# A change to a kernel

A Trainium2 kernel in raw Bass. Each change is traced through the code before it is run; then its result is given, and at the end why.

## The inputs

The reference program's inputs, by name, type and shape:

~~~text
L0_attn_x: float32 [2, 4096, 256]
L0_attn_time_mix_r: float32 [1, 1, 256]
L0_attn_time_mix_k: float32 [1, 1, 256]
L0_attn_time_mix_v: float32 [1, 1, 256]
L0_attn_W_r: float32 [256, 256]
L0_attn_W_k: float32 [256, 256]
L0_attn_W_v: float32 [256, 256]
L0_attn_W_o: float32 [256, 256]
L0_attn_time_decay: float32 [16, 16]
L0_attn_time_first: float32 [16, 16]
L0_attn_ln_gamma: float32 [256]
L0_attn_ln_beta: float32 [256]
L0_ffn_wqkv: float32 [2, 256, 1536]
L0_ffn_q_scale: float32 [2, 64]
L0_ffn_k_scale: float32 [2, 64]
L0_ffn_wo: float32 [2, 512, 256]
L0_ffn_ln_g: float32 [2, 256]
L0_ffn_ln_b: float32 [2, 256]
L0_ffn_w1: float32 [2, 256, 1364]
L0_ffn_b1: float32 [2, 1364]
L0_ffn_w2: float32 [2, 682, 256]
L0_ffn_b2: float32 [2, 256]
~~~

## The kernel

This version passes the check below. Parts that the changes do not touch are left out, as marked.

~~~python
from contextlib import ExitStack
import numpy as np
import concourse.bass as bass
from concourse import mybir
F32 = mybir.dt.float32
F32R = mybir.dt.float32r
ALU = mybir.AluOpType
ACT = mybir.ActivationFunctionType
AX_X = mybir.AxisListType.X
NB = 2
T = 4096
NWIN = T // 128
NG = NB * NWIN
C = 256
CH = 256
NCH = T // CH
HID = 682
TAIL = HID - 5 * 128
LOW = -1.0e38
MASKED = -1.0e30
EPS_W = 1e-8
EPS_LN = 1e-5
VEC = {"mix_r": 0, "mix_k": 2, "mix_v": 4, "decay": 6, "first": 8, "gamma": 10, "beta": 12,
       "lg": 14, "lb": 18, "b1a": 22, "b1g": 34}
NVEC = 46
class Queues:
    def __init__(self, nc, ctx):
        self.nc, self.ctx = nc, ctx
        self.sems, self.count = {}, {}
        self.q = {"pe": [], "act": [], "dve": [], "pool": [], "sp": []}
    def op(self, eng, fn, waits=(), sig=None, by=1):
        mark = None
        if sig is not None:
            if sig not in self.sems:
                self.sems[sig] = self.ctx.enter_context(self.nc.semaphore(sig))
                self.count[sig] = 0
            self.count[sig] += by
            mark = (sig, self.count[sig])
        self.q[eng].append((fn, [w for w in waits if w is not None], sig, by))
        return mark
    def run(self, eng, e):
        seen = {}
        for fn, waits, sig, by in self.q[eng]:
            for s, v in waits:
                if seen.get(s, 0) < v:
                    e.wait_ge(self.sems[s], v)
                    seen[s] = v
            if fn is None:
                continue
            ins = fn(e)
            if sig is not None:
                ins.then_inc(self.sems[sig], by)
def build(nc, x, wrkvo, wqkv, wo, w1, w2, b2, vec, qsk, tab, ident_d, grp_d, mask_d, out):
    ctx = ExitStack()
    with ctx:
        Q = Queues(nc, ctx)
        op = Q.op
        rwkv_d = nc.dram_tensor("rwkv_scratch", (NB, 2, 128, T), F32, kind="Internal").ap()
        x1_d = nc.dram_tensor("x1_scratch", (NB, T, C), F32, kind="Internal").ap()
        y_d = nc.dram_tensor("y_scratch", (NB, T, C), F32, kind="Internal").ap()
        def sb(name, shape, c=ctx, dt=F32):
            return c.enter_context(nc.sbuf_tensor(name, [128] + shape, dt))
        def pair(name, shape):
            return [sb(name + p, shape, dt=F32R) for p in "hl"]
        def weight_scratch(name, shape):
            return [nc.dram_tensor(name + p, tuple([128] + shape), F32, kind="Internal").ap() for p in "hl"]
# ... lines 67 to 70 left out
        PS = ctx.enter_context(nc.psum_tensor("ps", [128, 8, 512], F32))
# ... lines 72 to 74 left out
        WQ = pair("WQ", [2, 1536])
        WO = pair("WO", [4, 256])
# ... lines 77 to 84 left out
        def V(name, i):
            return vecs[:, VEC[name] + i:VEC[name] + i + 1]
        def dma(dst, src, waits, sig):
            return op("sp", lambda e: e.dma_start(dst, src), waits, sig, 16)
# ... lines 89 to 91 left out
        MH = op("pool", lambda e: e.memset(mhalf[:, :], -0.5), [], "mh")
        def inv_sqrt(ap, src, sig):
            w = ap.shape[-1]
            return op("pool", lambda e: e.tensor_tensor(ap, ap, mhalf[:, 0:w], ALU.pow), [src, MH], sig)
        EPSM = op("dve", lambda e: e.memset(epsw[:, :], EPS_W), [], "cst")
        m = op("act", lambda e: e.activation(wdec[:, :], vecs[:, VEC["decay"]:VEC["decay"] + 2], ACT.Exp),
               [LD0], "wdec_e")
        m = op("dve", lambda e: e.tensor_scalar(wdec[:, :], wdec[:, :], -1.0, None, ALU.mult), [m, LD0], "wdec")
        WU = op("dve", lambda e: e.tensor_tensor(wu[:, :], wdec[:, :], vecs[:, VEC["first"]:VEC["first"] + 2],
                                                 ALU.add), [m], "wdec")
        held = [[] for _ in range(8)]
        turn = [0]
        def bank():
            b = turn[0] % 8
            turn[0] += 1
            free, held[b] = held[b], None
            return b, list(free)
        def before(name, n, *rest):
            return M[(name, n, *rest)] if n >= 0 else None
        with ExitStack() as c1:
# ... lines 112 to 118 left out
            sg = sb("sg", [8, 2, CH], c1)
            mS = sb("mS", [4, 2, CH + 1], c1)
            bS = sb("bS", [3, 2, CH + 1], c1)
            aS = sb("aS", [2, 2, CH + 1], c1)
            Bc = sb("Bc", [NB, 2], c1)
            q1 = sb("q1", [2, 2, CH], c1)
            km = sb("km", [2, 2, CH], c1)
            BS = sb("BS", [2, 2, CH], c1)
            q2 = sb("q2", [2, CH], c1)
            f = sb("f", [2, 4, 2, CH], c1)
            n2 = sb("n2", [2, 2, CH], c1)
            num = sb("num", [2, 2, CH], c1)
            den = sb("den", [2, 2, CH], c1)
            rw = sb("rw", [2, 2, CH], c1)
# ... lines 133 to 140 left out
            LDW = dma(Wp1[:, :, :, :].rearrange("p m k n -> p (m k) n"),
                      wrkvo[0:3].rearrange("m (k p) n -> p (m k) n", p=128), [], "ldw")
            for m_, name in enumerate(("mix_r", "mix_k", "mix_v")):
                for c in range(2):
                    w = op("dve", lambda e, m_=m_, c=c, name=name: e.tensor_scalar(
                        Wc[:, m_, c, :], Wp1[:, m_, c, :], V(name, c), None, ALU.mult), [LDW, LD0], "wmix")
                    WMIX = op("dve", lambda e, m_=m_, c=c: e.tensor_tensor(
                        Wp1[:, m_, c, :], Wp1[:, m_, c, :], Wc[:, m_, c, :], ALU.subtract), [w], "wmix")
            op("dve", lambda e: e.memset(xT[:, :, :, 0:1], 0.0), [], "cst")
            op("dve", lambda e: e.memset(mS[:, :, :, 0:1], LOW), [], "cst")
            op("dve", lambda e: e.memset(aS[:, :, :, 0:1], 0.0), [], "cst")
            op("dve", lambda e: e.memset(Bc[:, :, :], 0.0), [], "cst")
            CST = op("dve", lambda e: e.memset(bS[:, :, :, 0:1], LOW), [], "cst")
            M = {}
            chunks = [(b, j) for j in range(NCH) for b in range(NB)]
            N = len(chunks)
            def load_chunk(n):
                b, j = chunks[n]
                M["ldx", n] = dma(xc[:, n % 4, :, :],
                                  x[b, j * CH:(j + 1) * CH, :].rearrange("(w p) c -> p w c", p=128),
                                  [before("xtr", n - 4)], f"ldx{n % 4}")
            def r_stats(n):
                p = n % 2
                for w in range(2):
                    s = op("dve", lambda e, w=w: e.bn_stats(mvs[:, p, w, :], xc[:, n % 4, w, :]),
                           [M["ldx", n], before("xn", n - 2)], "a_st")
                    g = op("dve", lambda e, w=w: e.bn_aggr(mva[:, p, w, :], mvs[:, p, w, :]), [s], "a_ag")
                r = op("dve", lambda e: e.tensor_scalar(rsd[:, p, :], mva[:, p, :, 1], EPS_LN, None, ALU.add),
                       [g], "a_rs")
                M["rsd", n] = inv_sqrt(rsd[:, p, :], r, "a_rq")
            def r_norm(n):
                p = n % 2
                for w in range(2):
                    M["xn", n] = op("dve", lambda e, w=w: e.tensor_scalar(
                        xc[:, n % 4, w, :], xc[:, n % 4, w, :], mva[:, p, w, 0:1], rsd[:, p, w:w + 1],
                        ALU.subtract, ALU.mult), [M["rsd", n]], "xn")
            def r_turn(n):
                p = n % 2
                k, free = bank()
# ... lines 180 to 185 left out
                last = None
                used = before("rkv", n - 2, 2)
                if n >= 2:
                    last = op("act", lambda e: e.activation(xT[:, p, :, 0:1], xT[:, p, :, CH:CH + 1], ACT.Copy),
                              [used, M["xT", n - 2]], "xTc")
                M["xT", n] = op("act", lambda e: e.activation(
                    xT[:, p, :, 1:CH + 1], PS[:, k, :].rearrange("p (c t) -> p c t", c=2), ACT.Copy),
                    [M["xtr", n], last, used, CST], "xT")
                held[k] = [M["xT", n]]
            def r_rkv(n):
                p = n % 2
                for i, (wsel, dst, fn, R, last) in enumerate(((1, kS, ACT.Copy, 6, "q2"), (2, vS, ACT.Copy, 7, "n2"),
                                                              (0, sg, ACT.Sigmoid, 8, "ns"))):
                    k, free = bank()
                    for g in range(2):
                        for c in range(2):
                            for a, W in enumerate((Wp1, Wc)):
                                M["rkv", n, i] = op("pe", lambda e, g=g, c=c, a=a, W=W, k=k, wsel=wsel: e.matmul(
                                    PS[:, k, g * 256:(g + 1) * 256], W[:, wsel, c, g * 128:(g + 1) * 128],
                                    xT[:, p, c, a:a + CH], start=(c + a == 0), stop=(c + a == 2)),
                                    [M["xT", n], WMIX] + free, "rkv" if (g, c, a) == (1, 1, 1) else None)
                    ws = [M["rkv", n, i], before(last, n - R)] + ([before("evv", n - R)] if i == 1 else [])
                    M["ev", n, i] = op("act", lambda e, k=k, dst=dst, fn=fn, R=R: e.activation(
                        dst[:, n % R, :, :], PS[:, k, :].rearrange("p (g t) -> p g t", g=2), fn), ws, "ev")
                    held[k] = [M["ev", n, i]]
            def r_max(n):
                s, p = n % 4, n % 2
                c = None
                if n >= 2:
                    c = op("dve", lambda e: e.tensor_copy(mS[:, s, :, 0:1], mS[:, (n - 2) % 4, :, CH:CH + 1]),
                           [M["msc", n - 2], before("q1", n - 4)], "msc0")
                for g in range(2):
                    M["msc", n] = op("dve", lambda e, g=g: e.tensor_tensor_scan(
                        mS[:, s, g, 1:CH + 1], wdec[:, g:g + 1].broadcast_to([128, CH]), kS[:, n % 6, g, :],
                        mS[:, s, g, 0:1], ALU.add, ALU.max), [M["ev", n, 0], c, WU, CST, before("bS", n - 4)], "msc")
                for g in range(2):
                    M["q1", n] = op("dve", lambda e, g=g: e.scalar_tensor_tensor(
                        out=q1[:, p, g, :], in0=mS[:, s, g, 0:CH], scalar=wdec[:, g:g + 1], in1=mS[:, s, g, 1:CH + 1],
                        op0=ALU.add, op1=ALU.subtract), [M["msc", n], before("bsc", n - 2)], "q1")
                M["km", n] = op("pool", lambda e: e.tensor_tensor(km[:, p, :, :], kS[:, n % 6, :, :],
                                                                  mS[:, s, :, 1:CH + 1], ALU.subtract),
                                [M["msc", n], before("bsc", n - 2)], "km")
            def r_weights(n):
                p = n % 2
                M["ec", n] = op("act", lambda e: e.activation(q1[:, p, :, :], q1[:, p, :, :], ACT.Exp),
                                [M["q1", n]], "ec")
                M["ed", n] = op("act", lambda e: e.activation(km[:, p, :, :], km[:, p, :, :], ACT.Exp),
                                [M["km", n]], "ed")
            def r_sum(n):
                b, p = chunks[n][0], n % 2
                for g in range(2):
                    M["bsc", n] = op("dve", lambda e, g=g: e.tensor_tensor_scan(
                        BS[:, p, g, :], q1[:, p, g, :], km[:, p, g, :], Bc[:, b, g:g + 1], ALU.mult, ALU.add),
                        [M["ec", n], M["ed", n], before("Bc", n - 2), before("bS", n - 2), CST], "bsc")
                M["Bc", n] = op("dve", lambda e: e.tensor_copy(Bc[:, b, :], BS[:, p, :, CH - 1]), [M["bsc", n]], "Bc")
            def r_log(n):
                p, s = n % 2, n % 3
                M["lB", n] = op("act", lambda e: e.activation(BS[:, p, :, :], BS[:, p, :, :], ACT.Ln,
                                                              bias=epsw[:, 0:1]), [M["Bc", n], EPSM], "lB")
                c = None
                if n >= 2:
                    c = op("pool", lambda e: e.tensor_copy(bS[:, s, :, 0:1], bS[:, (n - 2) % 3, :, CH:CH + 1]),
                           [M["bS", n - 2], before("q2", n - 3)], "bSc")
                M["bS", n] = op("pool", lambda e: e.tensor_tensor(bS[:, s, :, 1:CH + 1], mS[:, n % 4, :, 1:CH + 1],
                                                                  BS[:, p, :, :], ALU.add),
                                [M["lB", n], c, before("q2", n - 3), CST], "bS")
            def r_q(n):
                s, p = n % 3, n % 2
                for g in range(2):
                    M["q2", n] = op("dve", lambda e, g=g: e.scalar_tensor_tensor(
                        out=q2[:, g, :], in0=bS[:, s, g, 0:CH], scalar=wdec[:, g:g + 1], in1=kS[:, n % 6, g, :],
                        op0=ALU.add, op1=ALU.subtract), [M["bS", n], before("f", n - 1, 2)], "q2")
                used = [M["q2", n], before("dn", n - 2), before("n1", n - 2)]
                for i, o in ((1, ALU.max), (0, ALU.min)):
                    M["f", n, i] = op("dve", lambda e, i=i, o=o: e.tensor_scalar(f[:, p, i, :, :], q2[:, :, :], 0.0,
                                                                                 None, o), used, "f")
                for i, o in ((3, ALU.max), (2, ALU.min)):
                    for g in range(2):
                        M["f", n, i] = op("dve", lambda e, i=i, g=g, o=o: e.tensor_scalar(
                            f[:, p, i, g, :], q2[:, g, :], wu[:, g:g + 1], 0.0, ALU.subtract, o), used, "f")
            def r_exps(n):
                p = n % 2
                for i, sc_ in ((1, -1.0), (3, -1.0), (0, 1.0), (2, 1.0)):
                    M["xe", n, i] = op("act", lambda e, i=i, sc_=sc_: e.activation(
                        f[:, p, i, :, :], f[:, p, i, :, :], ACT.Exp, scale=sc_), [M["f", n, i]], "xe")
                M["evv", n] = op("pool", lambda e: e.tensor_tensor(f[:, p, 1, :, :], f[:, p, 1, :, :],
                                                                   vS[:, n % 7, :, :], ALU.mult), [M["xe", n, 1]], "evv")
                M["n2", n] = op("pool", lambda e: e.tensor_tensor(n2[:, p, :, :], f[:, p, 3, :, :], vS[:, n % 7, :, :],
                                                                  ALU.mult), [M["xe", n, 3], before("num", n - 2)], "n2")
            def r_acc(n):
                p = n % 2
                c = None
                if n >= 2:
                    c = op("dve", lambda e: e.tensor_copy(aS[:, p, :, 0:1], aS[:, p, :, CH:CH + 1]),
                           [M["asc", n - 2], M["n1", n - 2]], "asc0")
                for g in range(2):
                    M["asc", n] = op("dve", lambda e, g=g: e.tensor_tensor_scan(
                        aS[:, p, g, 1:CH + 1], f[:, p, 0, g, :], f[:, p, 1, g, :], aS[:, p, g, 0:1], ALU.mult, ALU.add),
                        [M["xe", n, 0], M["evv", n], c, CST], "asc")
                M["dn", n] = op("dve", lambda e: e.scalar_tensor_tensor(
                    out=den[:, p, :, :], in0=f[:, p, 2, :, :], scalar=epsw[:, 0:1], in1=f[:, p, 3, :, :],
                    op0=ALU.add, op1=ALU.add), [M["xe", n, 2], M["xe", n, 3], EPSM, before("rw", n - 2)], "dn")
                M["n1", n] = op("dve", lambda e: e.tensor_tensor(num[:, p, :, :], f[:, p, 2, :, :], aS[:, p, :, 0:CH],
                                                                 ALU.mult),
                                [M["xe", n, 2], M["asc", n], before("rw", n - 2)], "n1")
                M["num", n] = op("dve", lambda e: e.tensor_tensor(num[:, p, :, :], num[:, p, :, :], n2[:, p, :, :],
                                                                  ALU.add), [M["n1", n], M["n2", n]], "num")
            def r_logden(n):
                p = n % 2
                M["ld", n] = op("act", lambda e: e.activation(den[:, p, :, :], den[:, p, :, :], ACT.Ln), [M["dn", n]],
                                "ld")
            def r_recip(n):
                p = n % 2
                M["rd", n] = op("act", lambda e: e.activation(den[:, p, :, :], den[:, p, :, :], ACT.Exp, scale=-1.0),
                                [M["ld", n]], "rd")
            def r_gate(n):
                p = n % 2
                M["ns", n] = op("pool", lambda e: e.tensor_tensor(num[:, p, :, :], num[:, p, :, :], sg[:, n % 8, :, :],
                                                                  ALU.mult), [M["num", n], M["ev", n, 2]], "ns")
            def r_out(n):
                b, j = chunks[n]
                p = n % 2
                M["rw", n] = op("dve", lambda e: e.tensor_tensor(rw[:, p, :, :], num[:, p, :, :], den[:, p, :, :],
                                                                 ALU.mult),
                                [M["ns", n], M["rd", n], before("str", n - 2), before("bst", n - 2)], "rw")
                for g in range(2):
                    M["bst", n] = op("dve", lambda e, g=g: e.bn_stats(bst[:, b, g, j, :], rw[:, p, g, :]),
                                     [M["rw", n]], "bst")
                M["str", n] = dma(rwkv_d[b, :, :, j * CH:(j + 1) * CH].rearrange("g p t -> p g t"), rw[:, p, :, :],
                                  [M["rw", n]], f"str{p}")
            def weight_pieces(l):
                w = w1[l].rearrange("(k p) n -> p k n", p=128)
                A, tl = slice(0, 128), slice(0, TAIL)
                ps = [(WQ, lambda t, k=k, o=o: t[:, k, o:o + 768], A, 768,
                       [(A, 0, 768, wqkv[l, k * 128:(k + 1) * 128, o:o + 768], 0)])
                      for k in range(2) for o in (0, 768)]
                ps += [(WO, lambda t, k=k: t[:, k:k + 2, :].rearrange("p k n -> p (k n)"), A, 512,
                        [(A, 0, 512, wo[l, k * 128:(k + 2) * 128, :].rearrange("(k p) n -> p k n", p=128), 2)])
                       for k in (0, 2)]
                for k in range(2):
                    ps.append((W1, lambda t, k=k: t[:, k, 0:640], A, 640, [(A, 0, 640, w[:, k, 0:640], 0)]))
                    ps.append((W1, lambda t, k=k: t[:, k, 640:1386], A, 746,
                               [(A, 0, 640, w[:, k, HID:HID + 640], 0), (A, 640, TAIL, w[:, k, 640:HID], 0),
                                (A, 704, TAIL, w[:, k, HID + 640:2 * HID], 0)]))
                ps += [(W2, lambda t, k=k, m=m: t[:, k:k + m, :].rearrange("p k n -> p (k n)"), A, m * 256,
                        [(A, 0, m * 256, w2[l, k * 128:(k + m) * 128, :].rearrange("(k p) n -> p k n", p=128), m)])
                       for k, m in ((0, 3), (3, 2))]
                ps.append((W2, lambda t: t[0:TAIL + 1, 5, :], slice(0, TAIL + 1), 256,
                           [(tl, 0, 256, w2[l, 640:HID, :], 0), (slice(TAIL, TAIL + 1), 0, 256, b2[l:l + 1, :], 0)]))
                return ps
            half = len(weight_pieces(0))
            LW = {}
            def load_piece(i):
                l, (tiles, view, rows, n, parts) = todo[i]
                used = SPLIT[i - 2] if i >= 2 else None
                zero = None
                if n == 746:
                    zero = op("pool", lambda e: e.memset(raw[:, i % 2, 640 + TAIL:704], 0.0), [used], "w_z")
                for r, c, w, src, k in parts:
                    dst = raw[r, i % 2, c:c + w]
                    m = dma(dst.rearrange("p (k n) -> p k n", k=k) if k else dst, src, [used], f"w_ld{i % 2}")
                LW[i] = [m, zero]
            def split_piece(i):
                l, (tiles, view, rows, n, parts) = todo[i]
                src = raw[rows, i % 2, 0:n]
                ws = LW[i] + ([] if l else [WST])
                h = op("act", lambda e: e.activation(view(tiles[0]), src, ACT.Copy), ws, "w_hi")
                SPLIT.append(op("pool", lambda e: e.tensor_tensor(view(tiles[1]), src, view(tiles[0]).bitcast(F32),
                                                                  ALU.subtract), ws + [h], "w_lo"))
            def store_layer():
                for a in (0, 1):
                    for d, t in ((wq_d, WQ), (wo_d, WO), (w1_d, W1)):
                        dma(d[a], t[a][:, :, :].bitcast(F32), [SPLIT[-1]], "w_st")
                    dma(w2_d[a][:, 0:5, :], W2[a][:, 0:5, :].bitcast(F32), [SPLIT[-1]], "w_st")
                    m = dma(w2_d[a][0:TAIL + 1, 5, :], W2[a][0:TAIL + 1, 5, :].bitcast(F32), [SPLIT[-1]], "w_st")
                return m
            ORDER1 = [(11, r_logden), (7, r_log), (11, r_gate), (12, r_out), (9, r_exps), (5, r_weights),
                      (11, r_recip), (10, r_acc), (8, r_q), (6, r_sum), (4, r_max), (3, r_rkv), (2, r_turn),
                      (1, r_norm), (0, r_stats)]
            todo = [(l, p) for l in (1, 0) for p in weight_pieces(l)]
            split_load = {(1 if i < half else 5) + i: i for i in range(2 * half)}
            SPLIT = []
            WST = None
            load_chunk(0)
            load_chunk(1)
            for t in range(N + 13):
                for d, stage in ORDER1:
                    if 0 <= t - d < N:
                        stage(t - d)
                if t + 2 < N:
                    load_chunk(t + 2)
                if t - 1 in split_load:
                    split_piece(split_load[t - 1])
                    if len(SPLIT) == half:
                        WST = store_layer()
                if t in split_load:
                    load_piece(split_load[t])
            SPLIT_DONE = [SPLIT[-1], WST]
# ... lines 384 to 393 left out
            m = op("dve", lambda e: e.tensor_tensor(gtm[:, :, :, 2], gtm[:, :, :, 1], gtm[:, :, :, 1], ALU.mult),
                   [m], "g2")
            m = op("dve", lambda e: e.tensor_tensor(gtm[:, :, :, 3], gtm[:, :, :, 2], gmv[:, :, :, 1], ALU.add),
                   [m], "g2")
            G3 = op("pe", lambda e: e.matmul(PS[:, 1, 0:4], grp[:, :], gtm[:, :, :, 3].rearrange("p b g -> p (b g)"),
                                             start=True, stop=True), [m], "g1")
            m = op("dve", lambda e: e.tensor_scalar(gsc[:, :, :], PS[:, 1, 0:4].rearrange("p (b g) -> p b g", b=2),
                                                    EPS_LN, None, ALU.add), [G3], "g2")
            m = inv_sqrt(gsc[:, :, :].rearrange("p b g -> p (b g)"), m, "g4")
            for b in range(NB):
# ... lines 404 to 408 left out
            for b in range(NB):
                GN = op("dve", lambda e, b=b: e.tensor_tensor(gsh[:, b, :], vecs[:, VEC["beta"]:VEC["beta"] + 2],
                                                              gtm[:, b, :, 1], ALU.subtract), [m], "g2")
            STORED = [M["str", N - 1], M["str", N - 2]]
        U = 2 * NG
        NY, NV, NX = 9, 5, 7
# ... lines 415 to 444 left out
        PT = sb("PT", [8, 256])
# ... lines 446 to 462 left out
        END = op("dve", lambda e: e.memset(uT[1][0:64, 5, :].bitcast(F32), 0.0), [], "end")
        for eng in ("pe", "act", "pool", "sp"):
            op(eng, None, [END])
        dma(mask[:, :, :], mask_d, [END], "ld2")
        LD2 = dma(qsks[:, :, :], qsk, [END], "ld2")
        M = {}
        def first_win(n):
            return n % NWIN == 0
        def place(n):
            l, g = divmod(n, NG)
            return l, g, g // NWIN, g % NWIN
        def mm3(dst, L, R, start, stop, waits, sig):
            prods = ((0, 0), (1, 0), (0, 1))
            for i, (a, b) in enumerate(prods):
                last = op("pe", lambda e, a=a, b=b, i=i: e.matmul(dst, L(a), R(b), start=start and i == 0,
                                                                  stop=stop and i == 2),
                          waits, sig if i == 2 else None)
            return last
        def high(dst, src, waits, sig):
            return op("act", lambda e: e.activation(dst, src, ACT.Copy), waits, sig)
        def low(dst, src, hi, waits, sig, eng="dve"):
            return op(eng, lambda e: e.tensor_tensor(dst, src, hi.bitcast(F32), ALU.subtract), waits, sig)
        WREADY = {}
        def loads(n):
            l, g, b, w = place(n)
            rows = slice(w * 128, (w + 1) * 128)
            if l == 0:
                M["lrk", n] = dma(rk[:, n % 2, :, :], rwkv_d[b, :, :, rows].rearrange("g p t -> p g t"),
                                  [before("nT", n - 2)] + STORED, f"lrk{n % 2}")
        def load_x(n):
            l, g, b, w = place(n)
            if l == 0:
                M["lxi", n] = dma(xin[:, n % 2, :], x[b, w * 128:(w + 1) * 128, :], [before("x1", n - 2)],
                                  f"lxi{n % 2}")
        def load_y(n):
            l, g, b, w = place(n)
            rows = slice(w * 128, (w + 1) * 128)
            if l:
                M["y", n] = dma(y[:, n % NY, :], y_d[b, rows, :], [M["x2", n - NY], M["sty", g]], f"ly{n % 4}")
        def load_tab(n):
            l, g, b, w = place(n)
            rows = slice(w * 128, (w + 1) * 128)
            M["ltb", n] = dma(tb[:, n % 2, :], tab[rows, :], [before("rt", n - 2)], f"ltb{n % 2}")
        def load_x1(n):
            l, g, b, w = place(n)
            if l:
                M["lx1", n] = dma(x1i[:, n % 2, :], x1_d[b, w * 128:(w + 1) * 128, :],
                                  [M["stx", g], M["os", n - 2] if g >= 2 else None], f"lx1{n % 2}")
        def pre_norm(n):
            l, g, b, w = place(n)
            if l:
                return
            for c in range(2):
                M["nT", n] = op("pool", lambda e, c=c: e.tensor_scalar(
                    nT[:, c, :], rk[:, n % 2, c, :], gsc[:, b, c:c + 1], gsh[:, b, c:c + 1], ALU.mult, ALU.add),
                    [M["lrk", n], before("p0", n - 1), GN], "nT")
        def pre_mm(n):
            l, g, b, w = place(n)
            if l:
# ... lines 522 to 535 left out
            M["r0", n] = inv_sqrt(r0[:, :], a, "r0")
        def pre_y(n):
            if n < NG:
                M["y", n] = M["y0", n] = op("dve", lambda e: e.tensor_scalar(
                    y[:, n % NY, :], x1[:, n % 2, :], mv0[:, 0:1], r0[:, 0:1], ALU.subtract, ALU.mult),
                    [M["r0", n], before("x2", n - NY)], "y0")
        def a_rt(n):
            l = n // NG
            M["rt", n] = op("pool", lambda e: e.tensor_tensor(rt[:, n % 2, :], tb[:, n % 2, :], qsks[:, l, :],
                                                              ALU.mult),
                            [M["ltb", n], LD2, before("rope", n - 2, 0)], "rt")
        def a_hT(n):
            k, free = bank()
            for c in range(2):
# ... lines 550 to 564 left out
            M["hT", n] = c0 + [h, lo]
        def a_qkv(n, i):
            l = n // NG
            k, free = bank()
            M["qb", n, i] = k
            for c in range(2):
                M["p2", n, i] = mm3(PS[:, k, :], lambda a, c=c: hT[a][:, c, 1 - c:129 - c],
                                    lambda a, c=c: WQ[a][:, c, i * 512:(i + 1) * 512], c == 0, c == 1,
                                    M["hT", n] + free + [WREADY.get(("q", l))], "p2" if c else None)
        def a_square(n, i):
            k = M["qb", n, i]
            M["sq", n, i] = op("act", lambda e: e.activation(sq[:, i * 512:(i + 1) * 512], PS[:, k, :], ACT.Square),
                               [M["p2", n, i], before("ss", n - 1)], "sq")
        def a_rope(n, i):
            k = M["qb", n, i]
            X = PS[:, k, :].rearrange("p (h d) -> p h d", h=8)
            A = Ar[:, i * 512:(i + 1) * 512].rearrange("p (h d) -> p h d", h=8)
            B = Br[:, i * 512:(i + 1) * 512].rearrange("p (h d) -> p h d", h=8)
# ... lines 583 to 590 left out
            held[k] = [M["rope", n, i]]
        def a_v(n):
            k = M["qb", n, 2]
            src = PS[:, k, :].rearrange("p (h d) -> p h d", h=8)
            s = n % NV
            used = before("p6", n - NV + 1, 1)
            M["v", n] = high(vv[:, s, :, :], src, [M["p2", n, 2], used], "v")
            held[k] = [M["v", n]]
        def a_sums(n):
            M["ss", n] = op("dve", lambda e: e.tensor_reduce(
                ss[:, :], sq[:, :].rearrange("p (h d) -> p h d", h=16), AX_X, ALU.add),
                [M["sq", n, 0], M["sq", n, 1]], "ss")
            M["rsm", n] = op("dve", lambda e: e.tensor_scalar(rs[:, n % 2, :], ss[:, :], 1e-24, None, ALU.max),
                             [M["ss", n], before("kn", n - 2), before("sc", n - 2)], "rsm")
        def a_rot(n):
            for i, name in ((1, "kr"), (0, "qr")):
                r = slice(i * 512, (i + 1) * 512)
                M[name, n] = op("pool", lambda e, r=r: e.tensor_tensor(Ar[:, r], Ar[:, r], Br[:, r], ALU.add),
                                [M["rope", n, i]], name)
        def a_scale(n):
            M["rs", n] = inv_sqrt(rs[:, n % 2, :], M["rsm", n], "rs")
            A = Ar[:, 512:1024].rearrange("p (h d) -> p h d", h=8)
            M["kn", n] = op("pool", lambda e: e.tensor_tensor(
                A, A, rs[:, n % 2, 8:16].unsqueeze(2).broadcast_to([128, 8, 64]), ALU.mult),
                [M["kr", n], M["rs", n]], "kn")
            M["sc", n] = op("pool", lambda e: e.tensor_scalar(sc[:, n % 4, :], rs[:, n % 2, 0:8], 8.0, None, ALU.mult),
                            [M["rs", n], before("ex", n - 4, 1)], "sc")
        def a_qkT(n, i):
            k, free = bank()
            for c in range(4):
# ... lines 621 to 629 left out
            M["qkT", n, i] = lo
        def a_stack(n, i):
            lo_, hi_ = slice(0, 64), slice(64, 128)
            done = []
            for par, own, other in ((0, lo_, hi_), (1, hi_, lo_)):
                for a, rows in enumerate((own, other)):
                    src = kh if i else qT[a]
                    dst = kk[rows, n % 2, par, :, :] if i else qq[rows, par, :, :]
                    m = dma(dst.bitcast(F32), src[own, :, :].bitcast(F32), [M["qkT", n, i], before("p4", n - 1, 1)],
                            f"stk{i}{n % 2}")
                    done.append(m)
            M["kqd" if i else "qqd", n] = done[-1:]
        def cols(n):
            return (n % 2 * 128, n % 2 * 128 + 128) if first_win(n) else (0, 256)
        def b_scores(n, q):
            c0, c1 = cols(n)
            ks = [bank(), bank()]
# ... lines 647 to 667 left out
            M["nb", n, q] = op("dve", lambda e: e.scalar_tensor_tensor(
                out=nb[:, r], in0=mx[:, r], scalar=-1.0, in1=sc[:, n % 4, r], op0=ALU.mult, op1=ALU.mult),
                [m, M["sc", n], before("ex", n - 1, q)], "nb")
        def b_exp(n, q):
            c0, c1 = cols(n)
            for h in range(4 * q, 4 * q + 4):
                M["ex", n, q] = M["exh", n, h] = op("act", lambda e, h=h: e.activation(
                    Sm[:, h, c0:c1], Sm[:, h, c0:c1], ACT.Exp, bias=nb[:, h:h + 1], scale=sc[:, n % 4, h:h + 1],
                    accum_out=sm[:, n % 2, h:h + 1]), [M["nb", n, q], before("ro", n - 2, q)], "ex")
        def b_turn(n, j):
            c0, c1 = cols(n)
            k, free = bank()
            for i in range(2):
                for c in range(c0, c1, 128):
                    M["p5", n, j] = op("pe", lambda e, i=i, c=c: e.transpose(
                        PS[:, k, i * 256 + c:i * 256 + c + 128], Sm[:, 2 * j + i, c:c + 128], ident[:, :]),
                        [M["exh", n, 2 * j + 1]] + free, "p5" if i and c + 128 == c1 else None)
            used = before("p6", n - 1, j // 2)
            src = PS[:, k, :].rearrange("p (h j) -> p h j", h=2)[:, :, c0:c1]
            M["PT", n, j] = high(PT[:, 2 * j:2 * j + 2, c0:c1], src, [M["p5", n, j], used], "pt")
            held[k] = [M["PT", n, j]]
        def b_pv(n, q):
# ... lines 690 to 699 left out
            O = PS[:, k, 0:256].rearrange("p (h d) -> p h d", h=4)
# ... lines 701 to 706 left out
            held[k] = [M["on", n, q]]
        def c_oT(n):
            k, free = bank()
            for c in range(4):
                M["p7", n] = op("pe", lambda e, c=c: e.transpose(
                    PS[:, k, c * 128:(c + 1) * 128], oS[:, 2 * c:2 * c + 2, :].rearrange("p h d -> p (h d)"),
                    ident[:, :]), [M["on", n, 0], M["on", n, 1]] + free, "p7" if c == 3 else None)
            d = [oT[a][:, :, :].rearrange("p c t -> p (c t)") for a in (0, 1)]
            h = high(d[0], PS[:, k, :], [M["p7", n], before("p8", n - 1)], "oTh")
            M["oT", n] = low(d[1], PS[:, k, :], d[0], [h, before("p8", n - 1)], "oTl")
            held[k] = [M["oT", n]]
        def c_wo(n):
            l = n // NG
            k, free = bank()
            for c in range(4):
                M["p8", n] = mm3(PS[:, k, 0:256], lambda a, c=c: oT[a][:, c, :], lambda a, c=c: WO[a][:, c, :],
                                 c == 0, c == 3, [M["oT", n], WREADY.get(("o", l))] + free, "p8" if c == 3 else None)
            M["x2", n] = op("dve", lambda e: e.tensor_tensor(x2[:, n % NX, :], PS[:, k, 0:256], y[:, n % NY, :],
                                                             ALU.add),
                            [M["p8", n], M["y", n], before("x3", n - NX), before("h2", n - NX + 1)], "x2")
            held[k] = [M["x2", n]]
        def c_shift(n):
            s = n % 3
            ws = [M["x2", n], before("z", n - 3)]
            if first_win(n):
                if n:
                    ws.append(op("dve", lambda e: e.memset(h2[0:1, s, :], 0.0), [before("z", n - 3)], "h2z"))
            else:
                dma(h2[0:1, s, :], x2[127:128, (n - 1) % NX, 128:256], ws, f"h2{s}")
            M["h2", n] = dma(h2[1:128, s, :], x2[0:127, n % NX, 128:256], ws, f"h2{s}")
        def c_stats(n):
            a0 = op("dve", lambda e: e.bn_stats(st1[:, 0:6], x2[:, n % NX, 0:128]), [M["x2", n]], "ls")
            a = op("dve", lambda e: e.bn_stats(st1[:, 6:12], h2[:, n % 3, :]), [M["h2", n]], "ls")
            a = op("dve", lambda e: e.bn_aggr(mv1[:, n % 2, :], st1[:, :]), [a0, a, before("z", n - 2)], "ls")
            a = op("dve", lambda e: e.tensor_scalar(r1[:, n % 2, :], mv1[:, n % 2, 1:2], EPS_LN, None, ALU.add), [a], "ls")
            M["r1", n] = inv_sqrt(r1[:, n % 2, :], a, "r1")
        def c_z(n):
            used = before("p10", n - 2)
            op("dve", lambda e: e.tensor_scalar(z[:, n % 2, 0:128], x2[:, n % NX, 0:128], mv1[:, n % 2, 0:1], r1[:, n % 2, 0:1],
                                                ALU.subtract, ALU.mult), [M["r1", n], M["h2", n], used])
            M["z", n] = op("dve", lambda e: e.tensor_scalar(z[:, n % 2, 128:256], h2[:, n % 3, :], mv1[:, n % 2, 0:1], r1[:, n % 2, 0:1],
                                                            ALU.subtract, ALU.mult), [M["r1", n], used], "z")
        def c_zT(n):
            l = n // NG
            k, free = bank()
# ... lines 752 to 759 left out
            held[k] = [m]
            used = before("p11", n // 2 - 1, 2)
            half = slice(n % 2 * 128, n % 2 * 128 + 128)
            h = high(zT[0][:, :, half], zf[:, n % 2, :, :], [m, used], "zTh")
            M["zT", n] = low(zT[1][:, :, half], zf[:, n % 2, :, :], zT[0][:, :, half], [h, used], "zTl", "pool")
        def c_mlp(m, part):
            l = 2 * m // NG
            kg, fg = bank()
# ... lines 768 to 776 left out
            for k, free, o, wcol, w in prods:
                for c in range(2):
                    done = mm3(PS[0:w, k, o * 256:o * 256 + 256],
                               lambda a, c=c, wcol=wcol, w=w: W1[a][:, c, wcol:wcol + w], lambda a, c=c: zT[a][:, c, :],
                               c == 0, c == 1, [M["zT", 2 * m], M["zT", 2 * m + 1], WREADY.get(("1", l))] + free,
                               "p11" if c else None)
                M["p11", m, part] = done
# ... lines 784 to 792 left out
            for j in glus:
# ... lines 794 to 798 left out
                M["glu", m, part] = op("dve", lambda e, s=s, w=w, gl=gl, bi=bi, j=j: e.scalar_tensor_tensor(
                    out=Gl[0:w, j % 4, :], in0=s, scalar=bi, in1=gl, op0=ALU.add, op1=ALU.mult),
                    [M["p11", m, part], M["gl", m, j]], "glu")
            held[kg] = [M["glu", m, part], M["gl", m, glus[-1]]]
            held[ka] = [M["glu", m, part]]
        def c_u(m, part):
            used = before("p12", 2 * m - 1)
            A = slice(0, 128)
            for r, j, g in (((A, slice(2 * part, 2 * part + 2), slice(2 * part, 2 * part + 2)),) if part < 2 else
                            ((A, slice(4, 5), slice(0, 1)), (slice(0, TAIL), slice(5, 6), slice(1, 2)))):
                h = high(uT[0][r, j, :], Gl[r, g, :], [M["glu", m, part], used], "uh")
                M["u", m, part] = low(uT[1][r, j, :], Gl[r, g, :], uT[0][r, j, :], [h, used], "ul", "pool")
        def c_w2(n):
            l, g, b, w = place(n)
            k, free = bank()
            for j in range(6):
                kk = 128 if j < 5 else TAIL + 1
                M["p12", n] = mm3(PS[:, k, 0:256], lambda a, j=j, kk=kk: uT[a][0:kk, j, n % 2 * 128:n % 2 * 128 + 128],
                                  lambda a, j=j, kk=kk: W2[a][0:kk, j, :], j == 0, j == 5,
                                  [M["u", n // 2, 0], M["u", n // 2, 1], M["u", n // 2, 2], WREADY.get(("2", l))] + free, "p12" if j == 5 else None)
            a = M["x3", n] = op("dve", lambda e: e.tensor_tensor(os_[:, n % 2, :], PS[:, k, 0:256], x2[:, n % NX, :],
                                                                 ALU.add),
                                [M["p12", n], before("sto", n - 2)], "x3")
            held[k] = [a]
            rows = slice(w * 128, (w + 1) * 128)
            if l == 0:
                M["sto", n] = M["sty", g] = dma(y_d[b, rows, :], os_[:, n % 2, :], [a], f"sto{n % 2}")
                return
            a = M["os", n] = op("pool", lambda e: e.tensor_tensor(os_[:, n % 2, :], os_[:, n % 2, :],
                                                                  x1i[:, n % 2, :], ALU.add),
                                [a, M["lx1", n]], "os")
            M["sto", n] = dma(out[b, rows, :], os_[:, n % 2, :], [a], f"sto{n % 2}")
        def reload(key, pairs, last):
            for dst, src in pairs:
                WREADY[key, 1] = dma(dst.bitcast(F32), src, [last, SPLIT_DONE[-1]], "w_re" + key)
        def at_switch(fn):
            return lambda n: fn(n) if n == NG - 1 else None
        re_q = at_switch(lambda n: reload("q", [(WQ[a][:, :, :], wq_d[a]) for a in (0, 1)], M["p2", n, 2]))
        re_o = at_switch(lambda n: reload("o", [(WO[a][:, :, :], wo_d[a]) for a in (0, 1)], M["p8", n]))
        re_1 = at_switch(lambda n: reload("1", [(W1[a][:, :, :], w1_d[a]) for a in (0, 1)], M["p11", n // 2, 2]))
        re_2 = at_switch(lambda n: reload("2", [(W2[a][r, j, :], w2_d[a][r, j, :]) for a in (0, 1) for r, j in (
            (slice(0, 128), slice(0, 5)), (slice(0, TAIL + 1), slice(5, 6)))], M["p12", n]))
        def pairs(stage, which):
            return lambda n, *rest: stage(n // 2 if which is None else n - 1 + which, *rest) if n % 2 else None
        def parity(stage, odd):
            return lambda n, *rest: stage(n, *rest) if n % 2 == odd else None
        ORDER = [
            (12, c_z), (11, c_stats), (5, a_scale),
            (10, c_wo), (10, re_o), (10, c_shift), (9, c_oT), (7, b_exp, 1), (13, parity(c_zT, 1)), (8, b_pv, 0),
            (14, pairs(c_mlp, None), 0), (15, pairs(c_w2, 0)),
            (7, b_turn, 0), (7, b_turn, 1), (14, pairs(c_u, None), 0), (8, b_pv, 1),
            (14, pairs(c_mlp, None), 1), (15, pairs(c_w2, 1)), (15, re_2),
            (7, b_turn, 2), (7, b_turn, 3), (14, pairs(c_u, None), 1), (14, pairs(c_mlp, None), 2), (14, re_1),
            (6, b_scores, 0), (4, a_qkv, 1), (4, a_square, 1), (6, b_scores, 1), (14, pairs(c_u, None), 2),
            (5, a_qkT, 1), (4, a_rope, 1), (4, a_qkv, 0), (4, a_square, 0), (5, a_qkT, 0), (5, a_stack, 1), (5, a_stack, 0), (4, a_rope, 0),
            (4, a_qkv, 2), (4, re_q), (4, a_v), (6, b_exp, 0), (4, a_sums), (4, a_rot),
            (3, a_rt), (2, pre_y), (3, a_hT), (13, parity(c_zT, 0)), (1, pre_mm), (0, pre_norm), (0, load_x),
            (14, load_x1), (1, load_tab), (1, load_y)]
        loads(0)
        for t in range(U + 16):
            if t + 1 < U:
                loads(t + 1)
            for d, stage, *rest in ORDER:
                if 0 <= t - d < U:
                    stage(t - d, *rest)
        op("sp", None, [M["sto", U - 1], M["sto", U - 2], M["stx", NG - 1], M["stx", NG - 2]])
        block = ctx.enter_context(nc.Block())
        @block.sync
        def _(e):
            Q.run("sp", e)
        @block.tensor
        def _(e):
            Q.run("pe", e)
        @block.scalar
        def _(e):
            Q.run("act", e)
        @block.vector
        def _(e):
            Q.run("dve", e)
        @block.gpsimd
        def _(e):
            Q.run("pool", e)
def constants():
    f = np.float32
# ... lines 883 to 903 left out
def kernel(**inputs):
# ... lines 905 to 909 left out
    def per_partition(v):
        return v.reshape(-1, 128).T
# ... lines 912 to 934 left out
    args = {k: nc.dram_tensor(k, v.shape, _mybir.dt.from_np(v.dtype), kind="ExternalInput").ap()
            for k, v in arrays.items()}
    o = nc.dram_tensor("out_dram", (NB, T, C), _mybir.dt.float32, kind="ExternalOutput").ap()
# ... lines 938 to 941 left out
~~~

## The check

Each version is built for the chip and then run in the instruction-level simulator with its race detector on. The run must end, and the outputs must be finite and agree with the reference within bounds. A version can fail by a data race, a semaphore race, a deadlock, NaN or inf, wrong values, a read of memory that it has not written, or a refusal by the build. The simulator fills memory that was never written with NaN and refuses most reads of bytes that still belong to an earlier tile.

## Change 1, to the kernel above

~~~diff
--- before.py
+++ after.py
@@ -208,12 +208,19 @@
                     M["ev", n, i] = op("act", lambda e, k=k, dst=dst, fn=fn, R=R: e.activation(
                         dst[:, n % R, :, :], PS[:, k, :].rearrange("p (g t) -> p g t", g=2), fn), ws, "ev")
                     held[k] = [M["ev", n, i]]
+            def r_carry_max(n):
+                if n >= 2:
+                    M["msc0", n] = op("pool", lambda e: e.tensor_copy(mS[:, n % 4, :, 0:1],
+                                                                      mS[:, (n - 2) % 4, :, CH:CH + 1]),
+                                      [M["msc", n - 2], before("q1", n - 4)], "msc0")
+            def r_carry_acc(n):
+                p = n % 2
+                if n >= 2:
+                    M["asc0", n] = op("pool", lambda e: e.tensor_copy(aS[:, p, :, 0:1], aS[:, p, :, CH:CH + 1]),
+                                      [M["asc", n - 2], M["n1", n - 2]], "asc0")
             def r_max(n):
                 s, p = n % 4, n % 2
-                c = None
-                if n >= 2:
-                    c = op("dve", lambda e: e.tensor_copy(mS[:, s, :, 0:1], mS[:, (n - 2) % 4, :, CH:CH + 1]),
-                           [M["msc", n - 2], before("q1", n - 4)], "msc0")
+                c = M.get(("msc0", n))
                 for g in range(2):
                     M["msc", n] = op("dve", lambda e, g=g: e.tensor_tensor_scan(
                         mS[:, s, g, 1:CH + 1], wdec[:, g:g + 1].broadcast_to([128, CH]), kS[:, n % 6, g, :],
@@ -274,10 +281,7 @@
                                                                   ALU.mult), [M["xe", n, 3], before("num", n - 2)], "n2")
             def r_acc(n):
                 p = n % 2
-                c = None
-                if n >= 2:
-                    c = op("dve", lambda e: e.tensor_copy(aS[:, p, :, 0:1], aS[:, p, :, CH:CH + 1]),
-                           [M["asc", n - 2], M["n1", n - 2]], "asc0")
+                c = M.get(("asc0", n))
                 for g in range(2):
                     M["asc", n] = op("dve", lambda e, g=g: e.tensor_tensor_scan(
                         aS[:, p, g, 1:CH + 1], f[:, p, 0, g, :], f[:, p, 1, g, :], aS[:, p, g, 0:1], ALU.mult, ALU.add),
@@ -288,8 +292,6 @@
                 M["n1", n] = op("dve", lambda e: e.tensor_tensor(num[:, p, :, :], f[:, p, 2, :, :], aS[:, p, :, 0:CH],
                                                                  ALU.mult),
                                 [M["xe", n, 2], M["asc", n], before("rw", n - 2)], "n1")
-                M["num", n] = op("dve", lambda e: e.tensor_tensor(num[:, p, :, :], num[:, p, :, :], n2[:, p, :, :],
-                                                                  ALU.add), [M["n1", n], M["n2", n]], "num")
             def r_logden(n):
                 p = n % 2
                 M["ld", n] = op("act", lambda e: e.activation(den[:, p, :, :], den[:, p, :, :], ACT.Ln), [M["dn", n]],
@@ -300,6 +302,8 @@
                                 [M["ld", n]], "rd")
             def r_gate(n):
                 p = n % 2
+                M["num", n] = op("pool", lambda e: e.tensor_tensor(num[:, p, :, :], num[:, p, :, :], n2[:, p, :, :],
+                                                                   ALU.add), [M["n1", n], M["n2", n]], "num")
                 M["ns", n] = op("pool", lambda e: e.tensor_tensor(num[:, p, :, :], num[:, p, :, :], sg[:, n % 8, :, :],
                                                                   ALU.mult), [M["num", n], M["ev", n, 2]], "ns")
             def r_out(n):
@@ -359,9 +363,9 @@
                     dma(w2_d[a][:, 0:5, :], W2[a][:, 0:5, :].bitcast(F32), [SPLIT[-1]], "w_st")
                     m = dma(w2_d[a][0:TAIL + 1, 5, :], W2[a][0:TAIL + 1, 5, :].bitcast(F32), [SPLIT[-1]], "w_st")
                 return m
-            ORDER1 = [(11, r_logden), (7, r_log), (11, r_gate), (12, r_out), (9, r_exps), (5, r_weights),
-                      (11, r_recip), (10, r_acc), (8, r_q), (6, r_sum), (4, r_max), (3, r_rkv), (2, r_turn),
-                      (1, r_norm), (0, r_stats)]
+            ORDER1 = [(4, r_carry_max), (10, r_carry_acc), (11, r_logden), (7, r_log), (11, r_gate), (12, r_out),
+                      (9, r_exps), (5, r_weights), (11, r_recip), (10, r_acc), (8, r_q), (6, r_sum), (4, r_max),
+                      (2, r_turn), (3, r_rkv), (1, r_norm), (0, r_stats)]
             todo = [(l, p) for l in (1, 0) for p in weight_pieces(l)]
             split_load = {(1 if i < half else 5) + i: i for i in range(2 * half)}
             SPLIT = []
@@ -843,21 +847,24 @@
         def parity(stage, odd):
             return lambda n, *rest: stage(n, *rest) if n % 2 == odd else None
         ORDER = [
-            (12, c_z), (11, c_stats), (5, a_scale),
-            (10, c_wo), (10, re_o), (10, c_shift), (9, c_oT), (7, b_exp, 1), (13, parity(c_zT, 1)), (8, b_pv, 0),
-            (14, pairs(c_mlp, None), 0), (15, pairs(c_w2, 0)),
-            (7, b_turn, 0), (7, b_turn, 1), (14, pairs(c_u, None), 0), (8, b_pv, 1),
-            (14, pairs(c_mlp, None), 1), (15, pairs(c_w2, 1)), (15, re_2),
-            (7, b_turn, 2), (7, b_turn, 3), (14, pairs(c_u, None), 1), (14, pairs(c_mlp, None), 2), (14, re_1),
-            (6, b_scores, 0), (4, a_qkv, 1), (4, a_square, 1), (6, b_scores, 1), (14, pairs(c_u, None), 2),
-            (5, a_qkT, 1), (4, a_rope, 1), (4, a_qkv, 0), (4, a_square, 0), (5, a_qkT, 0), (5, a_stack, 1), (5, a_stack, 0), (4, a_rope, 0),
-            (4, a_qkv, 2), (4, re_q), (4, a_v), (6, b_exp, 0), (4, a_sums), (4, a_rot),
-            (3, a_rt), (2, pre_y), (3, a_hT), (13, parity(c_zT, 0)), (1, pre_mm), (0, pre_norm), (0, load_x),
-            (14, load_x1), (1, load_tab), (1, load_y)]
+            (0, pre_norm), (1, pre_y),
+            (10, c_z), (9, c_stats), (3, a_scale),
+            (8, c_wo), (8, re_o), (8, c_shift), (7, c_oT), (5, b_exp, 1), (11, parity(c_zT, 1)), (6, b_pv, 0),
+            (12, pairs(c_mlp, None), 0), (13, pairs(c_w2, 0)),
+            (5, b_turn, 0), (5, b_turn, 1), (12, pairs(c_u, None), 0), (6, b_pv, 1),
+            (12, pairs(c_mlp, None), 1), (13, pairs(c_w2, 1)), (13, re_2),
+            (5, b_turn, 2), (5, b_turn, 3), (12, pairs(c_u, None), 1), (12, pairs(c_mlp, None), 2), (12, re_1),
+            (4, b_scores, 0), (2, a_qkv, 1), (2, a_square, 1), (4, b_scores, 1), (12, pairs(c_u, None), 2),
+            (3, a_qkT, 1), (2, a_rope, 1), (2, a_qkv, 0), (2, a_square, 0), (3, a_qkT, 0), (3, a_stack, 1), (3, a_stack, 0), (2, a_rope, 0),
+            (2, a_qkv, 2), (2, re_q), (2, a_v), (4, b_exp, 0), (2, a_sums), (2, a_rot),
+            (1, a_rt), (1, a_hT), (11, parity(c_zT, 0)), (0, pre_mm), (0, load_x),
+            (12, load_x1), (0, load_tab), (0, load_y)]
         loads(0)
-        for t in range(U + 16):
+        load_x(0)
+        for t in range(U + 14):
             if t + 1 < U:
                 loads(t + 1)
+                load_x(t + 1)
             for d, stage, *rest in ORDER:
                 if 0 <= t - d < U:
                     stage(t - d, *rest)
~~~

### Trace

1. Hunks in order.
   - `r_carry_max` and `r_carry_acc` are new. They do the column-0 copies of `mS` (4 slots) and `aS` (2 slots) on pool, with semaphores `msc0` and `asc0`.
   - `r_max` and `r_acc` take `c` from `M.get`.
   - The `num` addition leaves dve in `r_acc` for pool in `r_gate`. It touches `num`, `n2` and semaphore `num`.
   - `ORDER1` puts the carries first and `r_turn` before `r_rkv`.
   - `ORDER` moves most distances down by 2, puts `pre_norm` and `pre_y` first, sets pre_mm to 0, load_tab and load_y to 0, and keeps `(0, load_x)`.
   - The loop gains `load_x(0)` and `load_x(t + 1)`, and runs U + 14 ticks.

2. `r_carry_max(n)` runs at tick n+4, before `r_max(n)` in the same tick, so `M.get(("msc0", n))` finds it for n >= 2. For n = 2 it writes slot 2 column 0 and reads slot 0 column 256 after `msc(0)`. `msc(0)` waited CST, so the memset of slot 2 is ordered before it. For n = 6 the old readers of slot 2 column 0 end with `q1(2)`, which is waited. Could `msc(n+2)` overwrite the source column while pool still reads it? No: `msc(n)` waits `msc0(n)`, and `msc(n+2)` follows on dve. The operands are F32 in SBUF, legal for pool, and only pool increments `msc0`. This part closes.

3. `r_carry_acc(n)` at tick n+10 waits `asc(n-2)` and `n1(n-2)`, both queued at tick n+8. `asc(n)` waits `c`, so column 0 is ready, and column 256 is read before it is rewritten. The memset of `aS` column 0 is behind CST, waited by `asc(0)`. The carry adds no cycle on pool, since everything the carry waits for is two ticks older.

4. `num` on pool: `n1(n)` writes, then pool adds `n2`, then `ns`, each with a wait. `n2(n)` at tick n+9 looks up `before("num", n - 2)`; `r_gate(n-2)` also runs at tick n+9 and stands earlier in `ORDER1`, so the key exists. `n1(n)` waits `rw(n-2)`, which waited `ns(n-2)`. The `num` buffer itself is safe.

5. The removed dve instruction carried a wait on `M["n2", n]`. What else leaned on it? `n2(n)` reads `f[:, p, 3, :, :]` on pool. The next writer of those bytes is `r_q(n+2)` on dve, whose list is `used = [M["q2", n], before("dn", n - 2), before("n1", n - 2)]`; no `n2`. In the old code `num(0)` sat in `r_acc(0)` at tick 10, ahead of `r_q(2)` on dve at tick 10, and waited `n2(0)`. That edge is gone.

6. Is there a substitute edge? For n >= 4, `asc(n-2)` waits `asc0(n-2)`, queued on pool at tick n+8, after `n2(n-2)` at tick n+7. The Trainium skill (GPSIMD Engine Reference) has an instruction complete only when all eight cores are done, and each core takes instructions in order. So from n = 4 on the edge is restored by accident.

7. For n = 2 and 3 there is no `asc0(0)` or `asc0(1)`. Pool at tick 9 holds `msc0(5)`, `bSc(2)`, `bS(2)`, `evv(0)`, `n2(0)`, `km(5)`. Dve before the write of `f[:, 0, 3]` at tick 10 waits `msc0(5)`, `evv(0)` through `asc(0)`, and `bS(2)` through `q2(2)`; all stand before `n2(0)` on pool. `n1(0)` and `dn(0)` wait only act and dve work. Could act pass it on? `ed(5)` waits `km(5)`, but dve waits `ed(5)` first in `r_sum(5)` at tick 11. `ed(4)` depends on `km(4)` from tick 8. `xn(8)` waits `rsd(8)`, also tick 8. `ldx(9)` was queued at tick 7. Nothing orders the pool read by `n2(0)` with the dve write of `f(2, 3)`; `n2(1)` against `f(3, 3)` at tick 11 is the same. This is a write after read without an edge, even though dve has several instructions to run first and the bytes may come out right.

8. Swap of `r_turn` and `r_rkv`: `r_turn(n)` at tick n+2 needs `rkv(n-2, 2)`, queued at tick n+1, so the lookup holds and xT has its wait. Each chunk still takes four banks, each carrying its evacuation in `held`. Part of r_turn is left out; the printed waits close.

9. `ORDER` shift: the a, b and c stages all move by 2, so their relative distances stay. `pre_y(n)` at tick n+1 runs before pre_mm of n+1, as `pre_y` did before. `load_y(n)` at tick n looks up `x2(n-9)`, queued at tick n-1; present. `load_tab(n)` at tick n feeds `a_rt` at n+1, with slot reuse behind `rt(n-2)`. The last stage ends at tick U+12, inside U+14.

10. `load_x`: how often does it run for each n? `load_x(0)` runs before the loop. At tick 0 come `load_x(1)`, then pre_mm(0), then `(0, load_x)`, which is `load_x(0)` again. Each later n up to NG-1 = 63 likewise gets two DMAs into `xin[:, n % 2, :]`, both waiting only `before("x1", n - 2)`, which is None for n = 0. No sp wait between the two covers the first.

11. For n = 0 both DMAs add 16 to `lxi0`. The first mark is 16 and the second 32, while pre_mm(0) is queued when only mark 16 exists. The consumer lines of `xin` are left out, but the two writes of one slot are printed, with no completion wait between them. The Trainium skill (DMA: Bandwidth & Descriptors) says two DMAs through one engine are not ordered, and two in flight on one semaphore can fill each other's count. So a second data race exists, together with a semaphore race on `lxi0`. The values written are identical, so neither wrong values nor NaN follows.

12. Weighing: no lookup fails and no cycle was found. The missing `n2` edge on `f` is met first, early in the first phase. The doubled `load_x` repeats a race in the second phase and adds the semaphore fault. A semaphore report could outrank only if the first race went unreported. The forecast is a data race.

Verdict before the run: it fails with a data race (chance of passing: 4 in 100).

### Result

The version failed with a data race.

~~~text
RaceCondition: Single-core race (core 0)
WRITE(f) without proper synchronization with prior op READ(f) which is Pool instruction #38, but this WRITE is only synchronized with Pool instructions through #37.
Prior Instruction I-51694 :  PL TensorTensor wait:S[xe]>=2 out=[dt.float32@n2_set:[[1024, 128], [1, 512]]] in=[dt.float32@f_set+1536:[[4096, 128], [1, 512]], dt.float32@vS_set:[[3584, 128], [1, 512]]] op=AluOpType.mult  update:S[n2]++1
Current Instruction I-37171 : DVE TensorScalarPtr out=[dt.float32@f_set+1536:[[4096, 128], [1, 256]]] in=[dt.float32@q2_set:[[512, 128], [1, 256]], dt.float32@wu_set:[[2, 128], [1, 1]], 0] op0=AluOpType.subtract reverse0=False op1=AluOpType.max reverse1=False apply_transpose=False is_tensor_scalar_addr=False is_scalar_tensor_tensor=False is_tensor_tensor_scan=False negate_second_output=False  update:S[f]++1
~~~

## Trying a fix

Steps 5 to 7 found this fault. Pool instruction #38 is `n2(0)`, reading slot 0, index 3 of `f` (offset 1536); the DVE write is `f(2, 3)` in `r_q(2)`, synchronized only through #37. `used` must name `n2`. Step 10's doubled `load_x` is mended too.

~~~diff
--- before.py
+++ after.py
@@ -263,5 +263,5 @@
                         out=q2[:, g, :], in0=bS[:, s, g, 0:CH], scalar=wdec[:, g:g + 1], in1=kS[:, n % 6, g, :],
                         op0=ALU.add, op1=ALU.subtract), [M["bS", n], before("f", n - 1, 2)], "q2")
-                used = [M["q2", n], before("dn", n - 2), before("n1", n - 2)]
+                used = [M["q2", n], before("dn", n - 2), before("n1", n - 2), before("n2", n - 2)]
                 for i, o in ((1, ALU.max), (0, ALU.min)):
                     M["f", n, i] = op("dve", lambda e, i=i, o=o: e.tensor_scalar(f[:, p, i, :, :], q2[:, :, :], 0.0,
@@ -858,5 +858,5 @@
             (3, a_qkT, 1), (2, a_rope, 1), (2, a_qkv, 0), (2, a_square, 0), (3, a_qkT, 0), (3, a_stack, 1), (3, a_stack, 0), (2, a_rope, 0),
             (2, a_qkv, 2), (2, re_q), (2, a_v), (4, b_exp, 0), (2, a_sums), (2, a_rot),
-            (1, a_rt), (1, a_hT), (11, parity(c_zT, 0)), (0, pre_mm), (0, load_x),
+            (1, a_rt), (1, a_hT), (11, parity(c_zT, 0)), (0, pre_mm),
             (12, load_x1), (0, load_tab), (0, load_y)]
         loads(0)
~~~

`n2(n-2)` is queued one tick before `r_q(n)`, so the lookup holds and the wait points backwards in queue order, which adds no cycle. `load_x(0)` and `load_x(t + 1)` still load every window once, ahead of `pre_mm`, and each waits for `x1(n-2)`. The pool moves leave no other printed slot uncovered. The remaining risk is in the second phase, where left-out lines of `pre_mm` and the shifted stages may lean on the old order. Chance of passing: 82 in 100.

The patched version passed the check.

The run confirms that the wait on `n2` closes the reported race and that the check finds no other fault with one `load_x` per window; the patched version was not run on a chip. The patch cures the fault. The other `f` writes now wait for `n2` too, though only index 3 needs it. Neither hunk was tested alone. "each waits for `x1(n-2)`" is false for windows 0 and 1, where `before` returns None.

## Why change 1 failed

The deciding rule comes from the message, and the Trainium skill's architecture page agrees: engines run in parallel unless a semaphore orders them. Before the change the `num` addition sat on DVE in `r_acc`, ahead of the write in `r_q`, and its wait on `M["n2", n]` protected these bytes.

On a chip nothing orders this pair either, so `n2(0)` could read overwritten values. DVE has scans to run first, so the bytes may often survive; not run.

The trace in hindsight. Steps 5 to 7 decided it: the lost wait, the later cover by `asc0`, and the gap at n = 2. The gap at n = 3 follows from the code but was not reported.

Step 7 is false in "Pool at tick 9 holds `msc0(5)`, `bSc(2)`, `bS(2)`, `evv(0)`, `n2(0)`, `km(5)`". `rsd(9)` and the `w_lo` of split piece 7 are there too, after `n2(0)`. DVE waits for `rsd(9)` only in `r_norm(9)`, behind `r_q(2)`, so the finding stands.

For the two loads of one window, steps 10 and 11 rest on left-out lines of `pre_mm`, where the `stx` store likely belongs: "No sp wait between the two covers the first" and the semaphore race on `lxi0` were guesses. By the printed lines a second data race does exist, but between loads of different windows, as the next paragraph shows. The patched version drops the doubled load, and no run shows whether it would fail alone.

Step 11 is false in "The values written are identical, so neither wrong values nor NaN follows". `load_x(2)` at tick 1 writes another window into the slot of the repeated `load_x(0)` and waits only for `before("x1", n - 2)`. Nothing printed orders those two writes, so the older window could land last.

To carry over. When an instruction moves to another engine, list each wait it carried and check which later reads and writes on the old engine relied on it. Do this separately for the first trips, where a guarded `if n >= 2` edge does not exist yet.
